# A change to a kernel

A Trainium2 kernel in raw Bass. Each change is traced through the code before it is run; then its result is given, and at the end why.

## The inputs

From the reference program:

~~~python
kernel_name = 'mk_adaln_ffn_d1_seqx_r4_9eb8d8'
~~~

The reference program's inputs, by name, type and shape:

~~~text
x: float32 [4, 512, 512]
itok_B_0_6: int32 [4]
L0_cond_W: float32 [512, 512]
L0_cond_A: float32 [8, 16, 512]
L0_cond_Bm: float32 [8, 512, 16]
L0_cond_scalings: float32 [8]
L0_ffn_amp_w: float32 [512, 512]
L0_ffn_amp_b: float32 [512]
L0_ffn_ph_w: float32 [512, 512]
L0_ffn_ph_b: float32 [512]
L0_ffn_ent_w: float32 [2, 512, 2048]
L0_ffn_ent_b: float32 [2, 2048]
L0_ffn_ent_pw: float32 [2, 2048, 512]
L0_ffn_ent_pb: float32 [2, 512]
L0_ffn_path_w: float32 [2, 2, 512, 512]
L0_ffn_path_b: float32 [2, 2, 512]
L0_ffn_phase: float32 [2, 2, 512]
L0_ffn_ln3_g: float32 [2, 512]
L0_ffn_ln3_b: float32 [2, 512]
L0_ffn_ln4_g: float32 [2, 512]
L0_ffn_ln4_b: float32 [2, 512]
~~~

## The kernel

This version passes the check below. Parts that the changes do not touch are left out, as marked.

~~~python
import concourse.bass as bass
from concourse import mybir
from contextlib import ExitStack
import math
F32 = mybir.dt.float32
F32R = mybir.dt.float32r
I32 = mybir.dt.int32
ACT = mybir.ActivationFunctionType
ALU = mybir.AluOpType
P = 128
D = 512
B = 4
T = 512
KT = D // P
NT = T // P
L = 2
F = 2048
FT = F // P
NADAPT, RANK = 8, 16
EPS = 1e-5
STAGES = 2 * L
RING = 4
PATH_LOAD = ((7, 9, 11, 13), (2, 5, 8, 11))
PATH_TILE = ((8, 11, 13, 15), (3, 6, 9, 12))
NSLICE = 8
AMP_B, PH_B = 0, KT
# ... lines 27 to 31 left out
SCALE = LN4_B + L * KT
# ... lines 33 to 37 left out
class Tally:
    def __init__(self, sem):
        self.sem, self.count, self.loop = sem, 0, 0
# ... lines 41 to 44 left out
    def inc(self, instruction, engine=None):
        self.count += 1
        instruction.then_inc(self.sem, 1)
        if engine is not None:
            engine.wait_ge(self.sem, self.loop + self.count)
def build(nc, xt, xr, wc, ap, bt, aa, idx, cols, phase, pathb, entpb, gb_rows, ent, path, out):
    ctx = ExitStack()
    with ctx:
        def sb(name, shape, dt=F32):
            return ctx.enter_context(nc.sbuf_tensor(name, shape, dt))
        def sem(name):
            return ctx.enter_context(nc.semaphore(name))
        stage_h = sb("stage_h", [P, STAGES, KT, D], F32R)
        stage_l = sb("stage_l", [P, STAGES, KT, D], F32R)
        fold = sb("fold", [P, KT, 2 * D])
        q_h = sb("q_h", [P, 2 * D], F32R)
# ... lines 61 to 70 stand in the diff
        x_l = sb("x_l", [P, KT, T], F32R)
        am_h = sb("am_h", [P, D], F32R)
        am_l = sb("am_l", [P, D], F32R)
        h_h = sb("h_h", [P, KT, T], F32R)
        h_l = sb("h_l", [P, KT, T], F32R)
        z_h = sb("z_h", [P, KT, T], F32R)
        z_l = sb("z_l", [P, KT, T], F32R)
        amp = sb("amp", [P, KT, T])
# ... lines 79 to 91 stand in the diff
        unread = sb("unread", [P, 1])
        half_pi = sb("half_pi", [P, 1])
        minus_quarter = sb("minus_quarter", [P, 1])
# ... lines 95 to 103 left out
        bank = [ctx.enter_context(nc.psum_tensor(f"bank{i}", [P, 512], F32)) for i in range(8)]
        raw_slot = [raw[:, 0, :], raw[:, 1, :], raw[:, 2, :],
                    work[:, 0:2, :].rearrange("p a b -> p (a b)")]
        ring_h = [h_h[:, 0:2, :], h_h[:, 2:4, :], z_h[:, 0:2, :], z_h[:, 2:4, :]]
# ... lines 108 to 119 stand in the diff
        small_in = sem("small_in")
        rows_in = sem("rows_in")
        entpb_in = sem("entpb_in")
        b_in = sem("b_in")
        a_in = sem("a_in")
        gb_in = sem("gb_in")
        raw_in = [sem(f"raw_in{s}") for s in range(RING)]
# ... lines 127 to 129 left out
        const_done = sem("const_done")
# ... lines 131 to 139 left out
        acc_done = sem("acc_done")
# ... lines 141 to 147 left out
        q_lo = sem("q_lo")
        mod_mm = sem("mod_mm")
        mod_in = sem("mod_in")
        scaled = sem("scaled")
        summed = sem("summed")
        mean_done = sem("mean_done")
# ... lines 154 to 159 stand in the diff
        y_mm = sem("y_mm")
        s_mm = sem("s_mm")
        l_mm = sem("l_mm")
        t_mm = sem("t_mm")
        v_done = sem("v_done")
        sq_done = sem("sq_done")
# ... lines 166 to 171 stand in the diff
        xhi = sem("xhi")
        xlo = sem("xlo")
        s_act = sem("s_act")
# ... lines 175 to 183 left out
        for l in range(L):
            for k in range(FT):
# ... lines 186 to 189 left out
        def raw_value(g):
            return 16 * (g // RING + 1)
        def slice_columns(s):
            h, m = divmod(s, KT)
            return slice((1 - h) * D + m * P, (1 - h) * D + (m + 1) * P)
# ... lines 195 to 200 stand in the diff
            base = LN3_G + (st // 2) * KT if st % 2 else LN4_G
            return col[:, base + k:base + k + 1]
        def shift_col(st, k):
            if st == 0:
                return None
            base = LN3_B + (st // 2) * KT if st % 2 else LN4_B
            return col[:, base + k:base + k + 1]
# ... lines 208 to 222 stand in the diff
        block = ctx.enter_context(nc.Block())
        @block.sync
        def _(sp):
            for k in range(KT):
                sp.dma_start(amp[:, k, :], wc[k]).then_inc(w_in[k], 16)
                sp.dma_start(fold[:, k, 0:D], ap[k, :, 0:D]).then_inc(amp_in[k], 16)
                sp.dma_start(fold[:, k, D:2 * D], ap[k, :, D:2 * D]).then_inc(ph_in[k], 16)
            sp.dma_start(gb[0:4, 0, :], phase).then_inc(rows_in, 16)
            sp.dma_start(gb[0:4, 1, :], pathb).then_inc(rows_in, 16)
# ... lines 232 to 238 stand in the diff
                if g >= RING:
                    was, wl, wk = STEPS[g - RING]
                    if was == "E":
                        sp.wait_ge(acc_done, wl * FT + wk + 1)
                    else:
                        sp.wait_ge(scaled, wl * KT + wk + 1)
                sp.dma_start(raw_slot[g % RING], (ent if kind == "E" else path)[l, k]).then_inc(
                    raw_in[g % RING], 16)
                if g == 1:
                    sp.wait_ge(const_done, 2)
                    for layer in range(L):
                        sp.dma_start(bias[0:1, 2 * layer, :], entpb[layer:layer + 1, :]).then_inc(entpb_in, 16)
# ... lines 251 to 257 stand in the diff
                    sp.dma_start(amp[:, :, :], xt[bass.ds(b + 1, 1)].rearrange(
                        "a p k t -> (a p) k t")).then_inc(x_in, 16)
                for i in range(NT):
                    sp.wait_ge(out_done, b * NT + i + 1 + NT)
                    sp.dma_start(out[bass.ds(b, 1)].rearrange("a p t d -> (a p) t d")[:, i, :],
                                 res[:, i, :]).then_inc(stored[i], 16)
                if with_next:
                    for i in range(NT):
# ... lines 266 to 271 stand in the diff
                batch(b, True)
            batch(B - 1, False)
            for i in range(NT):
                sp.wait_ge(stored[i], B * 16)
        @block.gpsimd
        def _(pool):
            own = Tally(pool_chain)
            own.inc(nc.gpsimd.memset(ident[:, :], 0.0), pool)
            nc.gpsimd.affine_select(out=ident[:, :], in_=ident[:, :], compare_op=ALU.not_equal, fill=1.0,
                                    base=0, pattern=[[-1, P]], channel_multiplier=1).then_inc(const_done, 1)
# ... lines 282 to 289 stand in the diff
            own.inc(nc.gpsimd.memset(newton_b[:, :], 1.5 * math.sqrt(D)), pool)
            nc.gpsimd.memset(corr[:, :], 0.0).then_inc(out_done, NT)
            nc.gpsimd.memset(root[:, :], 0.0).then_inc(v_done, NT)
            for l in range(L):
                pool.wait_ge(mod_in, 2 * (l + 1))
                for k in range(KT):
                    u = PATH_U[l] + k
                    g = at["P", l, k]
                    slot = raw_slot[g % RING].rearrange("p (a b) -> p a b", a=2)
                    pool.wait_ge(raw_in[g % RING], raw_value(g))
                    own.inc(nc.gpsimd.tensor_tensor(slot, slot, mod[:, :, :], ALU.mult), pool)
                    if u >= 2:
                        pool.wait_ge(stage_done, u - 1)
                    elif u == 0:
                        pool.wait_ge(llo, ITEMS)
# ... lines 305 to 310 stand in the diff
                pool.wait_ge(sq_done, b * 16 + n + tiles)
                own.inc(nc.gpsimd.tensor_tensor(var[:, c], sumsq[:, c], eps_sum[:, one], ALU.add), pool)
                own.inc(nc.gpsimd.tensor_tensor(root[:, c], var[:, c], minus_half[:, one], ALU.pow), pool)
                own.inc(nc.gpsimd.tensor_tensor(corr[:, c], root[:, c], root[:, c], ALU.mult), pool)
                own.inc(nc.gpsimd.tensor_tensor(corr[:, c], corr[:, c], var[:, c], ALU.mult), pool)
                own.inc(nc.gpsimd.tensor_tensor(corr[:, c], corr[:, c], newton_a[:, one], ALU.mult), pool)
                own.inc(nc.gpsimd.tensor_tensor(corr[:, c], corr[:, c], newton_b[:, one], ALU.add), pool)
                nc.gpsimd.tensor_tensor(rstd[:, c], root[:, c], corr[:, c], ALU.mult).then_inc(r_done, 1)
            pool.wait_ge(gb_in, 16)
            links = 6 * STAGES * NT // 2
            def batch(b, with_next):
                for st in range(STAGES):
                    token_scale(b, st, 0)
                    if with_next or st < STAGES - 1:
# ... lines 325 to 328 left out
                    if st == 0:
                        pool.wait_ge(res_in, b * 16 + 16)
                        for i in range(NT):
                            nc.gpsimd.tensor_tensor(res[:, i, :], res[:, i, :], gb[:, 1, :],
                                                    ALU.add).then_inc(res_done, 1)
                if with_next:
                    for i in range(NT):
                        pool.wait_ge(gained, b * NT + i + 1)
                        nc.gpsimd.tensor_tensor(res[:, i, :], work[:, i, :], res[:, i, :],
                                                ALU.add).then_inc(out_done, 1)
# ... lines 339 to 344 left out
        def _(act):
            for k in range(KT):
                act.wait_ge(w_in[k], 16)
                nc.scalar.activation(x_h[:, k, :], amp[:, k, :], ACT.Copy).then_inc(hi_done, 1)
                for landed, c in ((amp_in[k], slice(0, D)), (ph_in[k], slice(D, 2 * D))):
                    act.wait_ge(landed, 16)
                    nc.scalar.activation(mb_h[:, k, c], fold[:, k, c], ACT.Copy).then_inc(hi_done, 1)
            act.wait_ge(b_in, 16)
            nc.scalar.activation(am_h[:, :], b_raw, ACT.Copy).then_inc(b_hi, 1)
            act.wait_ge(reduced, 1)
            nc.scalar.activation(work[0:4, 1, :], gb[0:4, 0, :], ACT.Sin).then_inc(trig, 1)
            nc.scalar.activation(work[0:4, 0, :], gb[0:4, 0, :], ACT.Abs).then_inc(act_chain, 1)
            act.wait_ge(act_chain, 1)
            act.wait_ge(const_done, 3)
            nc.scalar.activation(work[0:4, 0, :], work[0:4, 0, :], ACT.Sin, scale=-1.0,
                                 bias=half_pi[0:4, :]).then_inc(trig, 1)
            def ent_high(slot, e, source, landed):
                act.wait_ge(raw_in[source], landed)
                if e >= RING:
                    act.wait_ge(step_done, e - RING + 1)
                nc.scalar.activation(ring_h[slot], raw_slot[source].rearrange("p (a b) -> p a b", a=2),
                                     ACT.Copy).then_inc(hi_done, 1)
            def ent_split(l, k):
                g = at["E", l, k]
                ent_high(k % RING, l * FT + k, g % RING, raw_value(g))
            def stage_sum(u, source):
                nc.scalar.activation(tile[u % 2], source, ACT.Copy,
                                     accum_out=rowsum[:, u:u + 1]).then_inc(summed, 1)
            def stage_high(u, st, k):
                gain, mean = gain_col(st, k), negmean[:, u:u + 1]
                act.wait_ge(summed, u + 1)
                nc.scalar.activation(mean, rowsum[:, u:u + 1], ACT.Copy, scale=-1.0 / D).then_inc(mean_done, 1)
                act.wait_ge(mean_done, u + 1)
                nc.scalar.activation(tile[u % 2], tile[u % 2], ACT.Identity, bias=mean).then_inc(centred, 1)
                act.wait_ge(centred, u + 1)
                nc.scalar.activation(stage_h[:, st, k, :], tile[u % 2], ACT.Copy,
# ... lines 381 to 385 left out
            def ent_sum(l, k):
                if k == 0:
                    act.wait_ge(step_done, (l + 1) * FT)
                act.wait_ge(stage_done, ENT_U[l] + k - 1)
# ... lines 390 to 402 stand in the diff
                                     ACT.Copy).then_inc(xhi, 1)
            def gate(bb, s, place):
                m = s % KT
                act.wait_ge(s_mm, bb * NSLICE + s + 1)
                if s < KT:
                    nc.scalar.activation(place[m], bank[m][:, :], ACT.Tanh,
                                         bias=col[:, PH_B + m:PH_B + m + 1]).then_inc(s_act, 1)
                else:
                    nc.scalar.activation(place[m], bank[m][:, :], ACT.Sigmoid,
                                         bias=col[:, AMP_B + m:AMP_B + m + 1]).then_inc(s_act, 1)
            def turn_abs(bb, m, place):
                act.wait_ge(s_act, bb * NSLICE + m + 1)
                nc.scalar.activation(place[m], place[m], ACT.Abs,
                                     bias=minus_quarter[:, :]).then_inc(abs_done, 1)
            def turn_sin(bb, m, place):
                act.wait_ge(abs_done, bb * KT + m + 1)
                nc.scalar.activation(place[m], place[m], ACT.Sin, scale=-math.pi,
                                     bias=half_pi[:, :]).then_inc(sin_done, 1)
            def h_high(bb, m, place):
                act.wait_ge(h_done, bb * KT + m + 1)
                nc.scalar.activation(h_h[:, m, :], place[m], ACT.Copy).then_inc(hhi, 1)
            for k in range(RING):
                ent_split(0, k)
            for m in range(KT):
                act.wait_ge(m_mm, m + 1)
                nc.scalar.activation(fold[:, m, 0:D], bank[m][:, :], ACT.Copy).then_inc(m_act, 1)
# ... lines 429 to 445 stand in the diff
            for k in range(2 * RING, FT):
                ent_and_path(0, k)
            act.wait_ge(mod_mm, 2)
            for p in range(2):
                nc.scalar.activation(mod[:, p, :], bank[2 + p][:, :], ACT.Copy).then_inc(mod_in, 1)
# ... lines 451 to 466 left out
            for k in range(RING, FT):
                ent_and_path(1, k)
                if k < 2 * RING:
                    turn_abs(0, k - RING, gates)
                elif k < 3 * RING:
                    turn_sin(0, k - 2 * RING, gates)
# ... lines 473 to 491 left out
            act.wait_ge(acc_done, L * FT)
# ... lines 493 to 498 left out
            def z_high(b, st, i):
                t = st * NT + i
                act.wait_ge(t_mm, b * 12 + t + 1)
                nc.scalar.activation(z_h[:, :, i * P:(i + 1) * P],
                                     bank[4 + t % 2][:, :].rearrange("p (k t) -> p k t", k=KT),
                                     ACT.Copy).then_inc(zhi, 1)
            def square(b, st, i):
                n = st * NT + i
# ... lines 507 to 513 stand in the diff
                for pos, (kind, one, two) in enumerate(seq):
                    if pos >= LAG and transposed(seq[pos - LAG]):
                        z_high(b, *seq[pos - LAG][1:])
                    if kind == "Y":
                        square(b, one, two)
                    else:
                        gate(b + 1, one, turn if one < KT else gates)
                        if 0 < one < KT:
                            turn_abs(b + 1, one - 1, turn)
                        if one > KT:
                            h_high(b + 1, one - KT - 1, turn)
                        if one == KT - 1:
                            turn_abs(b + 1, KT - 1, turn)
                            for m in range(KT):
                                turn_sin(b + 1, m, turn)
# ... lines 529 to 536 stand in the diff
                            x_high(b + 1, pos - X_AT[0])
            with act.Fori(0, B - 1) as b:
                batch(b, True)
            batch(B - 1, False)
        @block.vector
        def _(dve):
            own = Tally(dve_chain)
            ph, kk = gb[0:4, 0, :], work[0:4, 0, :]
            def fold_low(k):
                dve.wait_ge(hi_done, 3 * k + 1)
                nc.vector.tensor_tensor(x_l[:, k, :], amp[:, k, :], x_h[:, k, :].bitcast(F32),
                                        ALU.subtract).then_inc(lo_done, 1)
                for n, c in enumerate((slice(0, D), slice(D, 2 * D))):
                    dve.wait_ge(hi_done, 3 * k + n + 2)
                    nc.vector.tensor_tensor(mb_l[:, k, c], fold[:, k, c], mb_h[:, k, c].bitcast(F32),
                                            ALU.subtract).then_inc(lo_done, 1)
# ... lines 553 to 555 left out
            nc.vector.tensor_tensor(am_l[:, :], b_raw, am_h[:, :].bitcast(F32), ALU.subtract).then_inc(b_lo, 1)
            dve.wait_ge(rows_in, 32)
            own.inc(nc.vector.tensor_scalar(kk, ph, 1.0 / (2 * math.pi), ROUND, ALU.mult, ALU.add), dve)
            own.inc(nc.vector.tensor_scalar(kk, kk, ROUND, None, ALU.subtract), dve)
            for part in TWO_PI:
                own.inc(nc.vector.scalar_tensor_tensor(ph, kk, -part, ph, ALU.mult, ALU.add), dve)
            nc.vector.tensor_scalar(ph, ph, PI_BELOW, -PI_BELOW, ALU.min, ALU.max).then_inc(reduced, 1)
            dve.wait_ge(trig, 2)
            dve.wait_ge(const_done, 5)
            nc.vector.tensor_tensor(mod_rows, work[0:4, 1, :], work[0:4, 0, :], ALU.add).then_inc(rows_done, 1)
            for l in range(L):
                own.inc(nc.vector.tensor_tensor(layer_rows[:, l:l + 1], ident[:, 2 * l:2 * l + 1],
                                                ident[:, 2 * l + 1:2 * l + 2], ALU.add), dve)
            dve.wait_ge(rows_done, 1)
# ... lines 570 to 583 stand in the diff
                dve.wait_ge(hi_done, LO_FOLD + e + 1)
                nc.vector.tensor_tensor(ring_l[slot], raw2, ring_h[slot].bitcast(F32),
                                        ALU.subtract).then_inc(lo_done, 1)
                if e == 0:
                    dve.wait_ge(entpb_in, 32)
                else:
                    dve.wait_ge(acc_done, e)
                nc.vector.scalar_tensor_tensor(bias[:, 2 * l, :], raw2[:, 1, :], col[:, ENT_B + e:ENT_B + e + 1],
                                               bias[:, 2 * l, :], ALU.mult, ALU.add).then_inc(acc_done, 1)
            def stage_tile(u, st, k):
                t = tile[u % 2]
                gain, shift = gain_col(st, k), shift_col(st, k)
                if shift is not None:
                    dve.wait_ge(centred, u + 1)
                    if st % 2 == 0:
                        dve.wait_ge(acc_done, (st // 2 + 1) * FT)
                    own.inc(nc.vector.scalar_tensor_tensor(bias[:, st, :], t, shift, bias[:, st, :],
                                                           ALU.mult, ALU.add), dve)
                dve.wait_ge(stage_hi, u + 1)
                high = stage_h[:, st, k, :].bitcast(F32)
                if gain is None:
                    low = nc.vector.tensor_tensor(stage_l[:, st, k, :], t, high, ALU.subtract)
                else:
                    low = nc.vector.scalar_tensor_tensor(stage_l[:, st, k, :], t, gain, high,
                                                         ALU.mult, ALU.subtract)
                low.then_inc(stage_done, 1)
            def ent_and_path(l, k):
                ent_low(l, k)
                if k in PATH_TILE[l]:
# ... lines 613 to 636 stand in the diff
                nc.vector.tensor_tensor(x_l[:, s, :], amp[:, s, :], x_h[:, s, :].bitcast(F32),
                                        ALU.subtract).then_inc(xlo, 1)
            for k in range(RING):
                ent_low(0, k)
# ... lines 641 to 659 stand in the diff
            def ent_tile(l, k):
                stage_tile(ENT_U[l] + k, 2 * l, k)
            def h_product(bb, m, place, gate):
                dve.wait_ge(sin_done, bb * KT + m + 1)
                dve.wait_ge(s_act, bb * NSLICE + KT + m + 1)
                nc.vector.scalar_tensor_tensor(place[m], place[m], math.sqrt(2), gate[m],
                                               ALU.mult, ALU.mult).then_inc(h_done, 1)
            def h_low(bb, m, place):
                dve.wait_ge(hhi, bb * KT + m + 1)
                nc.vector.tensor_tensor(h_l[:, m, :], place[m], h_h[:, m, :].bitcast(F32),
                                        ALU.subtract).then_inc(hlo, 1)
            for k in range(2 * RING, FT):
# ... lines 672 to 678 left out
            for k in range(2, FT):
# ... lines 680 to 689 left out
            def bias_centre(n):
# ... lines 691 to 694 left out
                nc.vector.tensor_scalar(bias[:, st, :], bias[:, st, :], negmean[:, c], None,
                                        ALU.add).then_inc(bias_done, 1)
# ... lines 697 to 702 left out
            def stage_out(b, st, i):
                n = st * NT + i
                dve.wait_ge(y_mm, b * 16 + n + 1)
                if st == 0:
                    dve.wait_ge(out_done, b * NT + i + 1)
                    nc.vector.tensor_tensor(work[:, i, :], bank[i][:, :], bias[:, st, :],
                                            ALU.add).then_inc(v_done, 1)
                else:
                    dve.wait_ge(r_done, b * 8 + (n - NT) // 2 + 1)
                    nc.vector.scalar_tensor_tensor(work[:, i, :], bank[i][:, :], rstd[:, n - NT:n - NT + 1],
                                                   bias[:, st, :], ALU.mult, ALU.add).then_inc(v_done, 1)
            def z_low(b, st, i):
                t = st * NT + i
                dve.wait_ge(zhi, b * 12 + t + 1)
                nc.vector.tensor_tensor(z_l[:, :, i * P:(i + 1) * P],
                                        bank[4 + t % 2][:, :].rearrange("p (k t) -> p k t", k=KT),
                                        z_h[:, :, i * P:(i + 1) * P].bitcast(F32), ALU.subtract).then_inc(zlo, 1)
            def gain_out(b, i, alone=False):
                n = (STAGES - 1) * NT + i
                dve.wait_ge(r_done, b * 8 + n // 2 + 1 + (alone and i == NT - 1))
                nc.vector.scalar_tensor_tensor(work[:, i, :], work[:, i, :], rstd[:, n:n + 1], gb[:, 0, :],
                                               ALU.mult, ALU.mult).then_inc(gained, 1)
            def finish(b, i):
                dve.wait_ge(gained, b * NT + i + 1)
                dve.wait_ge(res_done, b * NT + i + 1)
                nc.vector.tensor_tensor(res[:, i, :], work[:, i, :], res[:, i, :], ALU.add).then_inc(out_done, 1)
            def batch(b, with_next):
                seq = order(with_next)
                for pos, (kind, one, two) in enumerate(seq):
                    if kind == "Y":
                        stage_out(b, one, two)
                        if not with_next and (one, two) == (STAGES - 1, 2):
# ... lines 735 to 737 left out
                    elif one >= KT:
                        h_product(b + 1, one - KT, turn, gates)
                        if one > KT:
                            h_low(b + 1, one - KT - 1, turn)
                        if one == NSLICE - 1:
                            h_low(b + 1, KT - 1, turn)
# ... lines 744 to 752 stand in the diff
                if with_next:
                    for i in range(NT):
                        gain_out(b, i)
# ... lines 756 to 760 left out
            with dve.Fori(0, B - 1) as b:
                batch(b, True)
            batch(B - 1, False)
        @block.tensor
        def _(pe):
            def split_product(dst, parts):
                passes = [(a, b) for lh, ll, rh, rl in parts for a, b in ((lh, rh), (lh, rl), (ll, rh))]
                for n, (a, b) in enumerate(passes):
                    last = nc.tensor.matmul(dst, a, b, start=n == 0, stop=n == len(passes) - 1)
                return last
            def fold_step(slot_h, slot_l, rhs_h, rhs_l, first_bank, first, final, each=None, identity=False):
                for m in range(KT):
                    s = slice(m * P, (m + 1) * P)
                    if identity:
                        nc.tensor.matmul(bank[first_bank + m][:, s], ident[:, :], ident[:, :], start=False,
                                         stop=False)
                    passes = ((slot_h[:, s], rhs_h), (slot_h[:, s], rhs_l), (slot_l[:, s], rhs_h))
                    for n, (a, b) in enumerate(passes):
                        last = nc.tensor.matmul(bank[first_bank + m][:, :], a, b, start=first and n == 0,
# ... lines 780 to 783 left out
            pe.wait_ge(const_done, 1)
            for n in range(WARM):
                nc.tensor.matmul(bank[0][:, 0:P], ident[:, :], ident[:, :], start=n == 0, stop=n == WARM - 1)
            for k in range(KT):
                for h in range(2):
                    c = slice(h * D, (h + 1) * D)
                    pe.wait_ge(lo_done, 3 * k + h + 2)
                    fold_step(x_h[:, k, :], x_l[:, k, :], mb_h[:, k, c], mb_l[:, k, c], h * KT,
                              k == 0, k == KT - 1, m_mm)
            pe.wait_ge(b_lo, 1)
            for h in range(2):
                pe.wait_ge(m_act, h + 1)
                c = slice(h * D, (h + 1) * D)
                split_product(bank[h][:, :], [
                    (am_h[:, k * P:(k + 1) * P], am_l[:, k * P:(k + 1) * P], mb_h[:, k, c], mb_l[:, k, c])
                    for k in range(KT)]).then_inc(q_mm, 1)
            def spread_mod(l, first_bank):
                for p in range(2):
                    row = 2 * l + p
                    last = nc.tensor.matmul(bank[first_bank + p][:, :], ident[0:4, row:row + 1].to_broadcast([4, P]),
                                            mod_rows, start=True, stop=True)
                last.then_inc(mod_mm, 1)
# ... lines 806 to 809 left out
            def ent_rest(l):
                with pe.Fori(0, FT // RING - 2) as i:
                    for j in range(RING):
                        ent_step(l, j, l * FT + RING + j + 1 + i * RING, False, False)
# ... lines 814 to 837 stand in the diff
            ent_last(0)
            def slice_product(bb, s, dst):
# ... lines 840 to 846 stand in the diff
                                    for k in range(KT)]).then_inc(s_mm, 1)
            for s in range(KT):
                if s == 2:
                    pe.wait_ge(mod_in, 4)
                slice_product(0, s, bank[s][:, :])
            pe.wait_ge(summed, ENT_U[0] + KT)
            for j in range(RING):
                ent_step(1, j, FT + j + 1, j == 0, False)
            ent_rest(1)
            ent_last(1)
# ... lines 857 to 868 stand in the diff
                n = st * NT + i
                s = slice(i * P, (i + 1) * P)
                if st == 0:
                    if i == 0:
                        pe.wait_ge(s_act, b * NSLICE + NSLICE)
# ... lines 874 to 879 left out
                if st == STAGES - 1 and with_next:
                    pe.wait_ge(s_act, b * NSLICE + NSLICE + KT + i + 1)
                split_product(bank[i][:, :], [(src_h[:, k, s], src_l[:, k, s], stage_h[:, st, k, :],
                                               stage_l[:, st, k, :]) for k in range(KT)]).then_inc(y_mm, 1)
            def transpose_tile(b, st, i):
# ... lines 885 to 888 left out
                for k in range(KT):
                    last = nc.tensor.transpose(bank[4 + t % 2][:, k * P:(k + 1) * P], work[:, i, k * P:(k + 1) * P],
                                               ident[:, :])
                last.then_inc(t_mm, 1)
            def batch(b, with_next):
                seq = order(with_next)
                for pos, (kind, one, two) in enumerate(seq):
                    if kind == "Y":
                        stage_product(b, one, two, with_next)
                    else:
                        if one < KT:
                            pe.wait_ge(v_done, b * 16 + 2 * NT + one + 1 + NT)
                        else:
                            pe.wait_ge(s_act, b * NSLICE + NSLICE + one - KT + 1)
# ... lines 903 to 914 stand in the diff
def kernel(**inputs):
    import numpy as np
    import concourse.bacc as bacc
# ... lines 918 to 924 left out
    tokens = x.reshape(B, P, NT, D)
    arrays = {
        "xt": tokens.reshape(B, P, NT, KT, P).transpose(0, 4, 3, 2, 1).reshape(B, P, KT, T),
# ... lines 928 to 930 left out
        "bt": a("L0_cond_Bm").reshape(NADAPT, KT, P, RANK).transpose(2, 1, 0, 3).reshape(P, KT * NADAPT * RANK),
        "aa": a("L0_cond_A").reshape(NADAPT * RANK, D),
        "idx": a("itok_B_0_6"),
        "cols": np.concatenate([
            columns(f("amp_b"), KT), columns(f("ph_b"), KT), columns(f("ent_b"), FT),
            columns(f("ln3_g"), KT), columns(f("ln3_b"), KT), columns(f("ln4_g"), KT), columns(f("ln4_b"), KT),
            np.repeat(a("L0_cond_scalings"), RANK).reshape(P, 1)], axis=1),
        "phase": f("phase").reshape(L * 2, D),
        "pathb": f("path_b").reshape(L * 2, D),
# ... lines 940 to 954 left out
~~~

## The check

Each version is built for the chip and then run in the instruction-level simulator with its race detector on. The run must end, and the outputs must be finite and agree with the reference within bounds. A version can fail by a data race, a semaphore race, a deadlock, NaN or inf, wrong values, a read of memory that it has not written, or a refusal by the build. The simulator fills memory that was never written with NaN and refuses most reads of bytes that still belong to an earlier tile. The race detector takes semaphore waits and drains, with what follows from them, as order. Queue order serves between TensorE's matmuls and transposes, except in the row-tile case below; on another engine it does not order a compute instruction's write after an earlier compute instruction's read, whatever the distance. It also counts as data races, when nothing orders them, two engines on one PSUM bank and 32-partition quadrant, reads included; two matmuls from different row tiles of one tiling mode into one bank and quadrant; and two Pool instructions in which different Q7 cores both read or both write the same 16 partitions, the cores being counted from each operand's start partition. A wait on an engine's compute instruction covers its earlier compute instructions. Most reads of SBUF or PSUM bytes last written under another tensor's name are refused, padding included.

## Change 1, to the kernel above

~~~diff
--- before.py
+++ after.py
@@ -61,10 +61,12 @@
         q_l = sb("q_l", [P, 2 * D], F32R)
         bias = sb("bias", [P, STAGES, D])
         gb = sb("gb", [P, 2, D])
-        a_all = sb("a_all", [P, D])
+        a_stack = sb("a_stack", [P, D], F32R)
+        q_stack = sb("q_stack", [P, D], F32R)
+        select = sb("select", [P, 7 * RANK], F32R)
+        target = sb("target", [P, 7 * RANK])
         col = sb("col", [P, NCOLS])
         ident = sb("ident", [P, P])
-        ones = sb("ones", [P, P])
         mb_h = sb("mb_h", [P, KT, 2 * D], F32R)
         mb_l = sb("mb_l", [P, KT, 2 * D], F32R)
         x_h = sb("x_h", [P, KT, T], F32R)
@@ -79,13 +81,9 @@
         work = sb("work", [P, NT, D])
         mod = sb("mod", [P, 2, D])
         raw = sb("raw", [P, 3, 2 * D])
-        junk = sb("junk", [P, D])
         idx_i = sb("idx_i", [P, B], I32)
         idx_f = sb("idx_f", [P, B])
-        pcol_i = sb("pcol_i", [P, 1], I32)
-        pcol = sb("pcol", [P, 1])
-        pick = sb("pick", [P, B])
-        tmp4 = sb("tmp4", [P, B])
+        target_i = sb("target_i", [P, RANK], I32)
         rowsum = sb("rowsum", [P, 16 + STAGES])
         negmean = sb("negmean", [P, 16 + STAGES])
         layer_rows = sb("layer_rows", [P, L])
@@ -108,12 +106,17 @@
         ring_l = [h_l[:, 0:2, :], h_l[:, 2:4, :], z_l[:, 0:2, :], z_l[:, 2:4, :]]
         tile = [work[:, 2, :], work[:, 3, :]]
         b_raw = work[:, 2, :]
+        a_raw = work[:, 3, :]
+        ones = work[:, 0, 0:P]
         lsum = [raw[:, 2, 0:D], raw[:, 2, D:2 * D]]
         turn = [mod[:, 0, :], mod[:, 1, :], lsum[0], lsum[1]]
         gates = [amp[:, m, :] for m in range(KT)]
         res = raw[:, 0:2, :].rearrange("p a (b c) -> p (a b) c", b=2)
         lsum_first = tile
-        mod_rows = junk[0:4, :]
+        mod_rows = gb[0:4, 0, :]
+        pick_q_low, pick_a_low, pick_a_high, pick_q_high = [
+            select[:, u * RANK:(u + 3) * RANK] for u in (0, 1, 2, 4)]
+        STACK = [slice(0, 3 * RANK), slice(64, 64 + 3 * RANK)]
         w_in = [sem(f"w_in{k}") for k in range(KT)]
         amp_in = [sem(f"amp_in{k}") for k in range(KT)]
         ph_in = [sem(f"ph_in{k}") for k in range(KT)]
@@ -154,6 +157,7 @@
         centred = sem("centred")
         stage_hi = sem("stage_hi")
         stage_done = sem("stage_done")
+        ones_done = sem("ones_done")
         bias_mm = sem("bias_mm")
         bias_sum = sem("bias_sum")
         bias_done = sem("bias_done")
@@ -166,6 +170,13 @@
         r_done = sem("r_done")
         zhi = sem("zhi")
         zlo = sem("zlo")
+        scaled_a = sem("scaled_a")
+        a_split = sem("a_split")
+        select_done = sem("select_done")
+        a_mm = sem("a_mm")
+        q_sel_mm = sem("q_sel_mm")
+        a_stacked = sem("a_stacked")
+        q_stacked = sem("q_stacked")
         lsum_done = sem("lsum_done")
         lhi = sem("lhi")
         llo = sem("llo")
@@ -195,6 +206,8 @@
         def lora_tile(c):
             h, k = divmod(c - 1, KT)
             return k, slice((1 - h) * D, (2 - h) * D)
+        def stack_rows(c):
+            return STACK[(c - 1) // KT]
         def gain_col(st, k):
             if st == 0:
                 return None
@@ -208,15 +221,17 @@
         PATH_U = [2 * l * KT for l in range(L)]
         ENT_U = [(2 * l + 1) * KT for l in range(L)]
         LO_FOLD = 3 * KT
+        LORA_GROUPS = ((), (1, 2, 3), (4, 5, 6), (7, 8))
         BIAS_ORDER = (0, 1, 3, 2)
         WARM = 11
-        ITEMS = NSLICE + 1
+        ITEMS = NSLICE
         def order(with_next):
             y = [("Y", st, i) for st in range(STAGES) for i in range(NT)]
             s = [("S", s, 0) for s in range(NSLICE)] if with_next else []
             return y[:12] + s + y[12:]
         LAG = 2
-        LORA_AT = 2
+        SELECT_AT = 1
+        LORA_AT = 4
         X_AT = (7, 8)
         def transposed(item):
             return item[0] == "Y" and item[1] < STAGES - 1
@@ -232,7 +247,7 @@
             sp.dma_start(col[:, :], cols).then_inc(small_in, 16)
             sp.dma_start(idx_i[:, :], idx.partition_broadcast(P)).then_inc(small_in, 16)
             sp.dma_start(b_raw, bt).then_inc(b_in, 16)
-            sp.dma_start(a_all[:, :], aa).then_inc(a_in, 16)
+            sp.dma_start(a_raw, aa).then_inc(a_in, 16)
             for g, (kind, l, k) in enumerate(STEPS):
                 if g == RING - 1:
                     sp.wait_ge(rows_done, L + 1)
@@ -251,7 +266,6 @@
                 if g == RING:
                     sp.wait_ge(lo_done, LO_FOLD)
                     sp.dma_start(amp[:, :, :], xt[0]).then_inc(x_in, 16)
-                    sp.dma_start(gb[:, :, :], gb_rows.partition_broadcast(P)).then_inc(gb_in, 16)
             def batch(b, with_next):
                 if with_next:
                     sp.wait_ge(hlo, b * KT + KT)
@@ -266,6 +280,8 @@
                         sp.wait_ge(stored[i], b * 16 + 16)
                     sp.dma_start(res, xr[bass.ds(b + 1, 1)].rearrange(
                         "a p t d -> (a p) t d")).then_inc(res_in, 16)
+            sp.wait_ge(mod_mm, 2)
+            sp.dma_start(gb[:, :, :], gb_rows.partition_broadcast(P)).then_inc(gb_in, 16)
             sp.wait_ge(acc_done, L * FT)
             sp.dma_start(res, xr[0]).then_inc(res_in, 16)
             with sp.Fori(0, B - 1) as b:
@@ -282,8 +298,8 @@
             nc.gpsimd.memset(bias[:, :, :], 0.0).then_inc(const_done, 1)
             nc.gpsimd.memset(half_pi[:, :], math.pi / 2).then_inc(const_done, 1)
             own.inc(nc.gpsimd.memset(minus_quarter[:, :], -0.25), pool)
-            nc.gpsimd.iota(pcol_i[:, :], [[0, 1]], base=0, channel_multiplier=1).then_inc(const_done, 1)
-            nc.gpsimd.memset(ones[:, :], 1.0).then_inc(const_done, 1)
+            nc.gpsimd.iota(target_i[:, :], [[-1, RANK]], base=0, channel_multiplier=1).then_inc(const_done, 1)
+            nc.gpsimd.memset(target[:, :], -1000.0).then_inc(const_done, 1)
             own.inc(nc.gpsimd.memset(minus_half[:, :], -0.5), pool)
             own.inc(nc.gpsimd.memset(eps_sum[:, :], D * EPS), pool)
             own.inc(nc.gpsimd.memset(newton_a[:, :], -0.5 * math.sqrt(D)), pool)
@@ -305,6 +321,8 @@
                     own.inc(nc.gpsimd.tensor_tensor(tile[u % 2], slot[:, 0, :], slot[:, 1, :], ALU.add), pool)
                     diagonal = tile[u % 2][:, k * P:(k + 1) * P]
                     nc.gpsimd.tensor_tensor(diagonal, diagonal, ident[:, :], ALU.add).then_inc(scaled, 1)
+            pool.wait_ge(acc_done, L * FT)
+            nc.gpsimd.memset(ones, 1.0).then_inc(ones_done, 1)
             def token_scale(b, st, i, tiles=2):
                 n = st * NT + i
                 c, one = slice(n, n + tiles), slice(0, tiles)
@@ -390,13 +408,14 @@
                 stage_sum(ENT_U[l] + k, bank[KT + k][:, :])
             def ent_tile_high(l, k):
                 stage_high(ENT_U[l] + k, 2 * l, k)
+            def stack_a(bb, source):
+                act.wait_ge(a_mm, bb + 1)
+                for rows in STACK:
+                    nc.scalar.activation(a_stack[rows, :], source[STACK[0], :], ACT.Copy).then_inc(a_stacked, 1)
             def lora_high(bb, c, place):
-                act.wait_ge(lsum_done, bb * ITEMS + c + 1)
-                if c == 0:
-                    nc.scalar.activation(am_h[:, :], place[0], ACT.Copy).then_inc(lhi, 1)
-                else:
-                    k, q = lora_tile(c)
-                    nc.scalar.activation(mb_h[:, k, q], place[c % 2], ACT.Copy).then_inc(lhi, 1)
+                act.wait_ge(lsum_done, bb * ITEMS + c)
+                k, q = lora_tile(c)
+                nc.scalar.activation(mb_h[:, k, q], place[c % 2], ACT.Copy).then_inc(lhi, 1)
             def x_high(bb, half):
                 act.wait_ge(x_in, bb * 16 + 16)
                 nc.scalar.activation(x_h[:, 2 * half:2 * half + 2, :], amp[:, 2 * half:2 * half + 2, :],
@@ -429,17 +448,19 @@
             for h in range(2):
                 act.wait_ge(q_mm, h + 1)
                 nc.scalar.activation(q_h[:, h * D:(h + 1) * D], bank[h][:, :], ACT.Copy).then_inc(q_hi, 1)
-            lora_high(0, 0, lsum_first)
+            act.wait_ge(scaled_a, 1)
+            nc.scalar.activation(am_h[:, :], a_raw, ACT.Copy).then_inc(a_split, 1)
             act.wait_ge(mod_mm, 1)
             for p in range(2):
                 nc.scalar.activation(mod[:, p, :], bank[2 + p][:, :], ACT.Copy).then_inc(mod_in, 1)
+            stack_a(0, bank[0])
             def ent_and_path(l, k):
                 ent_split(l, k)
                 if k in PATH_TILE[l]:
                     path_tile(l, PATH_TILE[l].index(k))
             for j in range(RING):
-                lora_high(0, 2 * j + 1, lsum_first)
-                lora_high(0, 2 * j + 2, lsum_first)
+                for c in LORA_GROUPS[j]:
+                    lora_high(0, c, lsum_first)
                 ent_and_path(0, RING + j)
             x_high(0, 0)
             x_high(0, 1)
@@ -507,7 +528,7 @@
                 if n:
                     act.wait_ge(sq_done, b * 16 + n)
                 act.wait_ge(v_done, b * 16 + n + 1 + NT)
-                nc.scalar.activation(junk[:, :], work[:, i, :], ACT.Square,
+                nc.scalar.activation(bank[7][:, :], work[:, i, :], ACT.Square,
                                      accum_out=sumsq[:, n:n + 1]).then_inc(sq_done, 1)
             def batch(b, with_next):
                 seq = order(with_next)
@@ -529,8 +550,8 @@
                         if one == NSLICE - 1:
                             h_high(b + 1, KT - 1, turn)
                     if with_next:
-                        if pos == 0:
-                            lora_high(b + 1, 0, lsum)
+                        if pos == SELECT_AT:
+                            stack_a(b + 1, bank[6])
                         if LORA_AT <= pos < LORA_AT + NSLICE:
                             lora_high(b + 1, pos - LORA_AT + 1, lsum)
                         if pos in X_AT:
@@ -570,14 +591,20 @@
             for l in range(L):
                 nc.vector.scalar_tensor_tensor(bias[0:4, 2 * l + 1, :], gb[0:4, 1, :], layer_rows[0:4, l:l + 1],
                                                mod_rows, ALU.mult, ALU.mult).then_inc(rows_done, 1)
+            dve.wait_ge(const_done, 5)
+            for unit in (2, 4, 5):
+                nc.vector.tensor_copy(target[:, unit * RANK:(unit + 1) * RANK], target_i[:, :])
             dve.wait_ge(small_in, 32)
             own.inc(nc.vector.tensor_copy(idx_f[:, :], idx_i[:, :]), dve)
-            own.inc(nc.vector.tensor_copy(pcol[:, :], pcol_i[:, :]), dve)
-            own.inc(nc.vector.tensor_scalar(idx_f[:, :], idx_f[:, :], -float(RANK), pcol[:, :], ALU.mult, ALU.add), dve)
-            own.inc(nc.vector.tensor_scalar(tmp4[:, :], idx_f[:, :], 0.0, None, ALU.is_ge), dve)
-            own.inc(nc.vector.scalar_tensor_tensor(tmp4[:, :], idx_f[:, :], float(RANK), tmp4[:, :],
-                                                   ALU.is_lt, ALU.mult), dve)
-            own.inc(nc.vector.tensor_scalar(pick[:, :], tmp4[:, :], col[:, SCALE:SCALE + 1], None, ALU.mult), dve)
+            own.inc(nc.vector.tensor_scalar(idx_f[:, :], idx_f[:, :], float(RANK), None, ALU.mult), dve)
+            dve.wait_ge(a_in, 16)
+            nc.vector.tensor_scalar(a_raw, a_raw, col[:, SCALE:SCALE + 1], None, ALU.mult).then_inc(scaled_a, 1)
+            def select_rows(bb):
+                nc.vector.tensor_scalar(select[:, :], target[:, :], idx_f[:, bass.ds(bb, 1)], None,
+                                        ALU.is_equal).then_inc(select_done, 1)
+            def stack_q(bb, half, source):
+                dve.wait_ge(q_sel_mm, 2 * bb + half + 1)
+                nc.vector.tensor_copy(q_stack[STACK[half], :], source[STACK[0], :]).then_inc(q_stacked, 1)
             def ent_low(l, k):
                 raw2 = raw_slot[at["E", l, k] % RING].rearrange("p (a b) -> p a b", a=2)
                 slot, e = k % RING, l * FT + k
@@ -613,24 +640,16 @@
                     path = PATH_TILE[l].index(k)
                     stage_tile(PATH_U[l] + path, 2 * l + 1, path)
             def lora_sum(bb, c, place, source):
-                if c == 0:
-                    nc.vector.tensor_scalar(place[0], a_all[:, :], pick[:, bass.ds(bb, 1)], None,
-                                            ALU.mult).then_inc(lsum_done, 1)
-                else:
-                    k, q = lora_tile(c)
-                    if c >= 2:
-                        dve.wait_ge(llo, bb * ITEMS + c - 1)
-                    dve.wait_ge(l_mm, bb * NSLICE + c)
-                    nc.vector.tensor_tensor(place[c % 2], source, fold[:, k, q],
-                                            ALU.add).then_inc(lsum_done, 1)
+                k, q = lora_tile(c)
+                if c > 2:
+                    dve.wait_ge(llo, bb * ITEMS + c - 2)
+                dve.wait_ge(l_mm, bb * NSLICE + c)
+                nc.vector.tensor_tensor(place[c % 2], source, fold[:, k, q], ALU.add).then_inc(lsum_done, 1)
             def lora_low(bb, c, place):
-                dve.wait_ge(lhi, bb * ITEMS + c + 1)
-                if c == 0:
-                    low, high = am_l[:, :], am_h[:, :]
-                else:
-                    k, q = lora_tile(c)
-                    low, high = mb_l[:, k, q], mb_h[:, k, q]
-                nc.vector.tensor_tensor(low, place[c % 2], high.bitcast(F32), ALU.subtract).then_inc(llo, 1)
+                k, q = lora_tile(c)
+                dve.wait_ge(lhi, bb * ITEMS + c)
+                nc.vector.tensor_tensor(mb_l[:, k, q], place[c % 2], mb_h[:, k, q].bitcast(F32),
+                                        ALU.subtract).then_inc(llo, 1)
             def x_low(bb, half):
                 s = slice(2 * half, 2 * half + 2)
                 dve.wait_ge(xhi, bb * 2 + half + 1)
@@ -641,19 +660,24 @@
             for m in range(KT):
                 dve.wait_ge(m_mm, KT + m + 1)
                 nc.vector.tensor_copy(fold[:, m, D:2 * D], bank[KT + m][:, :]).then_inc(m_dve, 1)
-            dve.wait_ge(a_in, 16)
-            lora_sum(0, 0, lsum_first, None)
+            select_rows(0)
             for h in range(2):
                 dve.wait_ge(q_hi, h + 1)
                 nc.vector.tensor_tensor(q_l[:, h * D:(h + 1) * D], bank[h][:, :],
                                         q_h[:, h * D:(h + 1) * D].bitcast(F32), ALU.subtract).then_inc(q_lo, 1)
-            lora_low(0, 0, lsum_first)
+            dve.wait_ge(a_split, 1)
+            nc.vector.tensor_tensor(am_l[:, :], a_raw, am_h[:, :].bitcast(F32), ALU.subtract).then_inc(a_split, 1)
             dve.wait_ge(m_act, KT)
             for j in range(RING):
-                for c in (2 * j + 1, 2 * j + 2):
-                    lora_sum(0, c, lsum_first, bank[2 + (c - 1) % 2][:, :])
-                for c in (2 * j + 1, 2 * j + 2):
-                    lora_low(0, c, lsum_first)
+                if j == 0:
+                    stack_q(0, 0, bank[1])
+                    stack_q(0, 1, bank[0])
+                for c in LORA_GROUPS[j]:
+                    lora_sum(0, c, lsum_first, bank[(c + 1) % 4][:, :])
+                    if c > 1:
+                        lora_low(0, c - 1, lsum_first)
+                if j == RING - 1:
+                    lora_low(0, ITEMS, lsum_first)
                 ent_and_path(0, RING + j)
             x_low(0, 0)
             x_low(0, 1)
@@ -744,9 +768,13 @@
                     if pos >= LAG and transposed(seq[pos - LAG]):
                         z_low(b, *seq[pos - LAG][1:])
                     if with_next:
-                        c = 0 if pos == 0 else pos - LORA_AT + 1
-                        if pos == 0 or LORA_AT <= pos < LORA_AT + NSLICE:
-                            lora_sum(b + 1, c, lsum, bank[6 + (c - 1) % 2][:, :])
+                        if pos == 0:
+                            select_rows(b + 1)
+                        if SELECT_AT < pos < LORA_AT:
+                            stack_q(b + 1, pos - SELECT_AT - 1, bank[6])
+                        if LORA_AT <= pos < LORA_AT + NSLICE:
+                            c = pos - LORA_AT + 1
+                            lora_sum(b + 1, c, lsum, bank[6][:, :])
                             lora_low(b + 1, c, lsum)
                         if pos in X_AT:
                             x_low(b + 1, pos - X_AT[0])
@@ -814,24 +842,43 @@
             def ent_last(l):
                 for j in range(RING):
                     ent_step(l, j, (l + 1) * FT - RING + j + 1, False, j == RING - 1)
+            def select_a(bb, dst):
+                pe.wait_ge(select_done, bb + 1)
+                nc.tensor.matmul(dst[STACK[0], :], pick_a_high, am_h[:, :], start=True, stop=False)
+                nc.tensor.matmul(dst[STACK[0], :], pick_a_low, am_l[:, :], start=False,
+                                 stop=True).then_inc(a_mm, 1)
+            def select_q(bb, half, dst):
+                c = slice((1 - half) * D, (2 - half) * D)
+                nc.tensor.matmul(dst[STACK[0], :], pick_q_high, q_h[:, c], start=True, stop=False)
+                nc.tensor.matmul(dst[STACK[0], :], pick_q_low, q_l[:, c], start=False,
+                                 stop=True).then_inc(q_sel_mm, 1)
             def lora_product(bb, c, dst):
-                k, q = lora_tile(c)
-                s = slice(k * P, (k + 1) * P)
-                split_product(dst, [(am_h[:, s], am_l[:, s], q_h[:, q], q_l[:, q])]).then_inc(l_mm, 1)
+                k, _ = lora_tile(c)
+                rows = stack_rows(c)
+                if c == 1:
+                    pe.wait_ge(a_stacked, 2 * bb + 2)
+                    pe.wait_ge(q_stacked, 2 * bb + 2)
+                nc.tensor.matmul(dst, a_stack[rows, k * P:(k + 1) * P], q_stack[rows, :], start=True,
+                                 stop=True).then_inc(l_mm, 1)
             pe.wait_ge(rows_done, 1)
             pe.wait_ge(m_act, KT)
             spread_mod(0, 2)
             pe.wait_ge(m_dve, KT)
             for j in range(RING):
                 ent_step(0, j, j + 1, j == 0, False)
-                for c in (2 * j + 1, 2 * j + 2):
+                if j == 0:
+                    pe.wait_ge(a_split, 2)
+                    pe.wait_ge(q_lo, 2)
+                    select_a(0, bank[0])
+                    select_q(0, 0, bank[1])
+                    pe.wait_ge(a_stacked, 2)
+                    select_q(0, 1, bank[0])
+                for c in LORA_GROUPS[j]:
                     if c == 1:
-                        pe.wait_ge(llo, 1)
-                        pe.wait_ge(q_lo, 2)
                         pe.wait_ge(mod_in, 2)
-                    if c > 2:
-                        pe.wait_ge(lsum_done, c - 1)
-                    lora_product(0, c, bank[2 + (c - 1) % 2][:, :])
+                    if c > 4:
+                        pe.wait_ge(lsum_done, c - 4)
+                    lora_product(0, c, bank[(c + 1) % 4][:, :])
             ent_rest(0)
             pe.wait_ge(lsum_done, ITEMS)
             spread_mod(1, 2)
@@ -840,7 +887,7 @@
                 c = slice_columns(s)
                 if s == 0:
                     pe.wait_ge(xlo, bb * 2 + 2)
-                    pe.wait_ge(llo, bb * ITEMS + 1 + KT)
+                    pe.wait_ge(llo, bb * ITEMS + KT)
                 if s == KT:
                     pe.wait_ge(llo, bb * ITEMS + ITEMS)
                 split_product(dst, [(mb_h[:, k, c], mb_l[:, k, c], x_h[:, k, :], x_l[:, k, :])
@@ -857,12 +904,13 @@
             def spread_bias(n):
                 st = BIAS_ORDER[n]
                 pe.wait_ge(stage_done, STAGES * KT if st == 2 else ENT_U[1])
-                nc.tensor.matmul(bank[KT + st][:, :], ones[:, :], bias[:, st, :], start=True,
+                nc.tensor.matmul(bank[KT + st][:, :], ones, bias[:, st, :], start=True,
                                  stop=True).then_inc(bias_mm, 1)
             for m in range(KT):
                 pe.wait_ge(s_act, m + 1)
                 slice_product(0, KT + m, bank[m][:, :])
             pe.wait_ge(summed, ENT_U[1] + KT)
+            pe.wait_ge(ones_done, 1)
             for n in range(STAGES):
                 spread_bias(n)
             def stage_product(b, st, i, with_next):
@@ -903,12 +951,20 @@
                         slice_product(b + 1, one, bank[one % KT][:, :])
                     if pos >= LAG and transposed(seq[pos - LAG]):
                         transpose_tile(b, *seq[pos - LAG][1:])
+                    if with_next and pos == SELECT_AT:
+                        select_a(b + 1, bank[6])
+                    if with_next and SELECT_AT < pos < LORA_AT:
+                        half = pos - SELECT_AT - 1
+                        if half == 0:
+                            pe.wait_ge(a_stacked, 2 * (b + 1) + 2)
+                        else:
+                            pe.wait_ge(q_stacked, 2 * (b + 1) + 1)
+                        select_q(b + 1, half, bank[6])
                     if with_next and LORA_AT <= pos < LORA_AT + NSLICE:
                         c = pos - LORA_AT + 1
-                        pe.wait_ge(llo, (b + 1) * ITEMS + 1)
-                        if c > 2:
+                        if c > 1:
                             pe.wait_ge(lsum_done, (b + 1) * ITEMS + c - 1)
-                        lora_product(b + 1, c, bank[6 + (c - 1) % 2][:, :])
+                        lora_product(b + 1, c, bank[6][:, :])
             with pe.Fori(0, B - 1) as b:
                 batch(b, True)
             batch(B - 1, False)
~~~

### Trace

1. The hunks, in the diff's order.
 - Buffers: `a_all`, `ones`, `junk`, `pcol_i`, `pcol`, `pick`, `tmp4` go; `a_stack`, `q_stack`, `select`, `target`, `target_i` come.
 - Views: `a_raw` = work[:,3,:], `ones` = work[:,0,0:128], `mod_rows` = gb[0:4,0,:], `STACK` = rows 0:48 and 64:112.
 - Semaphores: `ones_done`, `scaled_a`, `a_split`, `select_done`, `a_mm`, `q_sel_mm`, `a_stacked`, `q_stacked`.
 - Constants: ITEMS 9 to 8, LORA_AT 2 to 4, SELECT_AT 1, LORA_GROUPS.
 - SP: A goes to `a_raw`; the `gb` load moves behind `mod_mm` 2.
 - Pool: iota and memset of the targets; memset of `ones` after `acc_done` 32.
 - ACT: `stack_a`, `lora_high` without item 0, `am_h` from `a_raw`, Square into bank 7.
 - DVE: target copies, `select_rows`, `stack_q`, new `lora_sum`/`lora_low` order.
 - PE: `select_a`, `select_q`, one stacked matmul per lora tile, new banks and waits.

2. Arithmetic of the selection. Units 2, 4, 5 of `target` hold p - j, the others -1000. `pick_a_high` (units 2,3,4) gives select/none/select, and `pick_a_low` (1,2,3) gives none/select/none, so the A stack is high, low, high. `pick_q_high` (4,5,6) and `pick_q_low` (0,1,2) give high, high, low. The product is hh + lh + hl. With `idx_f` = 16·idx the test p - j == 16·idx picks row 16·idx + j. The scale is now on A. The values are right.

3. Are the targets complete before `select_rows(0)`? Const increments are affine_select 1, bias 2, half_pi 3, iota 4, target 5, and DVE waits for 5. The three `tensor_copy` instructions carry no increment, but the later `own.inc` waits on DVE cover them. Closed.

4. Operands. ACT writes `a_stack[rows, :]` from source rows 0:48 to starts 0 and 64, and DVE does the same for `q_stack`. The selection outputs start at partition 0 with 48 rows. The stacked matmuls have K=48 at 0 or 64, legal row starts by the Trainium skill on TensorE (0/32/64/96). Square writes fp32 into bank 7, which the Trainium skill on PSUM allows to ScalarE.

5. Different row tiles in one bank? In the prologue c=1..8 use banks 2,3,0,1,2,3,0,1, and c=5 waits `lsum_done` 1, c=8 waits 4. In the batch everything is in bank 6, and c=5 waits for `lsum_done` base+4. Each change of row tile follows a DVE read of the earlier result. Closed.

6. `a_raw` and `am`. ACT rewrites `am_h` after `q_mm` 2; DVE rewrites `am_l` after `a_split` 1. PE waits for `a_split` 2 and `q_lo` 2. `lora_sum(0,1)` overwrites work[:,3] after `l_mm` 1, which follows `a_split` 2. Bank 0 is overwritten by `select_q(0,1)` only after `a_stacked` 2; bank 2 by c=1 after `mod_in` 2. All ordered.

7. `mod_rows` over the phase row: DVE waits for `trig` 2, which covers both ACT reads of gb. The later `gb` load waits for `mod_mm` 2, and SP had already waited for `rows_done` 3. Pool waits for `gb_in` before use. Closed by those waits.

8. `ones` in work[:,0]: slot 3 of the raw ring is finished by `acc_done` 32 and by Pool's own chain waits on its slot reads. PE waits for `ones_done`. `stage_out(0,0,0)` overwrites it after `y_mm`, later in PE's stream than the bias matmuls. Closed.

9. Deadlock in the prologue? The DVE order is sum1, sum2, low1, sum3 (llo 1), low2, step 5, sum4 (llo 2), low3, up to low8. ACT's highs need only sums, and PE's c=5 needs sum1. Pool's `llo` wait of 8 is met by the eight lows. In the batch, select_a at pos 1, q halves at pos 2 and 3, and tiles at 4..11 follow the same position on each engine. No cycle appears.

10. Is `lsum` free when the batch reuses it as `turn`? `turn = [mod0, mod1, lsum[0], lsum[1]]`. With LORA_AT = 4, c=8 falls at pos 11 with `place[c % 2]` = `lsum[0]`. On DVE at pos 11 the order is `stage_out` (v_done for n=11), `z_low(seq[9])`, then `lora_sum(8)`, `lora_low(8)`. The last reads `lsum[0]` and increments `llo` to base+8.

11. Who writes `lsum[0]` next? ACT at pos 14: `gate(b + 1, 2, turn)` writes `place[2]` = `lsum[0]`, after `act.wait_ge(s_mm, bb * NSLICE + 3)`. What PE knows before slice 2:
 - pos 14 waits `v_done` b*16+8+2+1+4, the tile n=10 from pos 10;
 - slice 0 waits `xlo` (pos 7, 8) and `llo` base+KT = base+4, the low of c=4 at pos 7;
 - `llo` base+8 is waited only at s == KT, pos 16;
 - the c=8 product waited `lsum_done` base+7.
 None covers `lora_low(8)`.

12. Does ACT itself know more? Its own `lora_high(8)` waits for `lsum_done` 8, which covers the sum but not the low. Square at pos 11 waits for `v_done` of n=11, incremented before `lora_low(8)`. `z_high` at pos 13 waits for the transpose of t=11. That transpose's waits are left out; its data need is v_done n=11, and its bank's previous tile t=9 is freed by `z_low` at pos 11, still ahead of `lora_low(8)` in the DVE stream. `turn_abs` waits on `s_act`, ACT's own. The printed lines give no edge from the read to the write.

13. The version before had c=8 at pos 9, so slice 2's wait for `v_done` n=10 covered its low. The shift by two positions removed that cover. For c=7 (`lsum[1]`, pos 10) slice 3's wait for n=11 still serves.

14. Rest of the batch: bank 6 is re-entered after `llo` 8 of the previous batch. `a_stack` and `q_stack` are rewritten after `a_mm` and `q_sel_mm`, behind the old products in PE order. Bank 7's former use by lora is gone.

15. Weighing: values, space and progress look sound. The one fault is the unordered pair of the DVE read of `lsum[0]` by `lora_low(b+1, 8)` and the ACT write by gate 2 of the same batch. In time the read probably comes first, so values would survive, but nothing orders it. The forecast is a report by the race detector.

Verdict before the run: it fails with a data race (chance of passing: 12 in 100).

### Result

The version failed with a data race.

~~~text
RaceCondition: Single-core race (core 0)
WRITE(raw) without proper synchronization with prior op READ(raw) which is DVE instruction #209, but this WRITE is only synchronized with DVE instructions through #208.
Prior Instruction I-1930 : DVE TensorTensor wait:S[lhi]>=R[DVE_tmp_1925] out=[dt.float32r@mb_l_set+3072:[[4096, 128], [1, 512]]] in=[dt.float32@raw_set+2048:[[3072, 128], [1, 512]], dt.float32@mb_h_set+3072:[[4096, 128], [1, 512]]] op=AluOpType.subtract  update:S[llo]++1
Current Instruction I-1229 : ACT Activation wait:S[s_mm]>=R[Activation_tmp_1137] out=[dt.float32@raw_set+2048:[[3072, 128], [1, 512]]] in=[dt.float32@bank2_set:[[512, 128], [1, 512]], dt.float32@col_set+6:[[73, 128], [1, 1]], 1, 0] func=ActivationFunctionType.Tanh  update:S[s_act]++1
~~~

## Trying a fix

Steps 10 to 12 found this: I-1930, DVE #209, is `lora_low(b + 1, 8)` reading `lsum[0]` at raw_set+2048; I-1229 is the Tanh of gate 2, and ACT knows only #208. Moving `LORA_AT` set it off. ACT must wait for `llo` base+8 before that gate.

~~~diff
--- before.py
+++ after.py
@@ -539,4 +539,6 @@
                         square(b, one, two)
                     else:
+                        if one == 2:
+                            act.wait_ge(llo, (b + 1) * ITEMS + ITEMS)
                         gate(b + 1, one, turn if one < KT else gates)
                         if 0 < one < KT:
~~~

The wait orders gate 2 after `lora_low(b + 1, 8)` and, through that instruction's `lhi` wait, after ACT's own read of `lsum[0]`. DVE issues the low at position 11 and needs only ACT's high from there, so position 14 can wait without a cycle. Later `llo` increments follow the counted ones on DVE. For `lsum[1]` slice 3's `v_done` wait still serves. The main risk is another race behind left-out lines. Chance of passing: 85 in 100.

The patched version passed the check.

The pass confirms that the added `llo` wait orders gate 2 after the eighth low and brings no deadlock; the patched version was not run on a chip. It cures the fault and gives up only gate 2's freedom to start before that low. The forecast's "needs only ACT's high from there" holds for the low alone: ahead of it, position 11 on DVE also waits for PE's `y_mm` and `l_mm`, Pool's `r_done` and ACT's `zhi`. PE and ACT give theirs at position 11 or earlier, so the wait at position 14 still closes no cycle. A PE wait before slice 2 would also serve.

## Why change 1 failed

A write must be ordered after an earlier read of the same bytes on another engine. The check takes semaphore waits and drains, with what follows from them, as that order, and the Trainium skill's big-picture page calls unsynchronised access to the same memory a real hazard. Before the change, c=8 sat at position 9, ahead of `stage_out` for n=10, so slice 2's `v_done` wait covered its low. On a chip the read probably finishes first, since several ACT instructions lie between `lora_high` 8 and gate 2, but nothing guarantees it.

The trace in hindsight. The forecast of a race was right. Steps 10 to 12 decided it, and step 13 names the lost cover. Step 12 rested partly on the left-out waits of `transpose_tile`; the message confirms that they give ACT no cover of that low. The patched version, which differs only by the added wait, settles in the simulator the doubts closed in steps 3 to 9 and 14: targets, row tiles, `ones`, the reused `gb` row and the prologue order. It settles nothing about the chip.

To carry over. When a change moves a buffer's last read to a later position of a software pipeline, recheck each later writer of every alias of that buffer: a wait on a counter from an earlier position, or on the sum before the read, does not cover the read.
